# A change to a kernel

A Trainium2 kernel in raw Bass. Each change is traced through the code before it is run; then its result is given, and at the end why.

## The inputs

From the reference program:

~~~python
kernel_name = 'mk_gnn_ffn_d1_gnn_r8_44c12b'
~~~

The reference program's inputs, by name, type and shape:

~~~text
x: float32 [6250, 256]
src: int32 [106250]
dst: int32 [106250]
edge_type_400: int32 [106250]
L0_gnn_rel1: float32 [400, 256]
L0_gnn_W_in1: float32 [256, 256]
L0_gnn_W_out1: float32 [256, 256]
L0_gnn_W_loop1: float32 [256, 256]
L0_gnn_b1: float32 [256]
L0_gnn_rel2: float32 [400, 256]
L0_gnn_W_in2: float32 [256, 256]
L0_gnn_W_out2: float32 [256, 256]
L0_gnn_W_loop2: float32 [256, 256]
L0_gnn_b2: float32 [256]
L0_gnn_res: float32 [1]
L0_gnn_mu_w: float32 [256, 256]
L0_gnn_mu_b: float32 [256]
L0_ffn_Wr: float32 [256, 8]
L0_ffn_br: float32 [8]
L0_ffn_W1: float32 [8, 256, 512]
L0_ffn_b1: float32 [8, 512]
L0_ffn_W2: float32 [8, 512, 256]
L0_ffn_b2: float32 [8, 256]
L0_ffn_gamma: float32 [256]
L0_ffn_beta: float32 [256]
~~~

## The kernel

This version passes the check below. Parts that the changes do not touch are left out, as marked.

~~~python
from contextlib import ExitStack
import concourse.bass as bass
from concourse import mybir
ALU = mybir.AluOpType
ACT = mybir.ActivationFunctionType
F32 = mybir.dt.float32
I32 = mybir.dt.int32
U32 = mybir.dt.uint32
F32R = mybir.dt.float32r
AX_X = mybir.AxisListType.X
ds = bass.ds
P = 128
NODES, DIM = 6250, 256
DC = DIM // P
CHUNK = 2 * P
CHUNKS = -(-NODES // CHUNK)
NODES_PAD = CHUNKS * CHUNK
EDGES = 106250
HALF = EDGES // 2
GROUP = 4
RING = 16
GROUPS_IN_RING = RING // GROUP
TILES_HALF = -(-HALF // (P * RING)) * RING
# ... lines 24 to 30 stand in the diff
assert NODES - 1 + WIN <= ACC_W
FAR = 16384
RELS = 400
TYPE_ROWS = GROUPS // 2
assert TYPE_ROWS <= P
FULL = RELS // P
REST = RELS - FULL * P
RCHUNKS = FULL + 1
assert 0 < REST and 2 * REST <= P
HID = 512
HC = HID // P
EXPERTS = 8
TOP = 2
EPS = 1e-5
DEEP = 4
BUFS = 4
CAPACITY = float(-(-NODES * 5 // (4 * EXPERTS)))
def wait_past(eng, sem, value):
    if not isinstance(value, int) or value > 0:
        eng.wait_ge(sem, value)
# ... lines 51 to 77 left out
    def free(self):
        self.nc.clear_and_free_semaphores(self.sems)
        self.nc.all_engine_barrier()
    def sb(self, name, shape, dt=F32):
        return self.ctx.enter_context(self.nc.sbuf_tensor(f"{self.name}_{name}", shape, dt))
    def ps(self, name, shape, dt=F32):
        return self.ctx.enter_context(self.nc.psum_tensor(f"{self.name}_{name}", shape, dt))
    def sem(self, name):
        self.sems.append(self.nc.alloc_semaphore(f"{self.name}_{name}"))
        return self.sems[-1]
def rows_of(dram, c):
    return dram[ds(c * CHUNK, CHUNK), :].rearrange("(j p) d -> p j d", p=P)
def product(pe, out, a, b, first=True, last=True):
    pe.matmul(out, a[1], b[0], start=first, stop=False)
    pe.matmul(out, a[0], b[1], start=False, stop=False)
    return pe.matmul(out, a[0], b[0], start=False, stop=last)
def phase_setup(nc, K, x, dst_tiles, src_tiles, res, emb, emb_t, types):
    with ExitStack() as ctx:
        s = Scope(nc, ctx, "set")
        dst_i = s.sb("dst_i", [P, TILES], I32)
# ... lines 98 to 110 stand in the diff
        e_t = s.sb("e_t", [P, BUFS, DC, CHUNK])
        stats = s.sb("stats", [P, BUFS, 2, 6])
        mv = s.sb("mv", [P, BUFS, 2, 2])
        rstd = s.sb("rstd", [P, BUFS, 2])
        tr = [s.ps(f"tr{b}", [P, DC, CHUNK]) for b in range(BUFS)]
        dst_in = s.sem("dst_in")
        types_in = s.sem("types_in")
        res_in = s.sem("res_in")
        src_in = s.sem("src_in")
        consts = s.sem("consts")
        zeroed = s.sem("zeroed")
        chain = s.sem("chain")
        reduced = s.sem("reduced")
        x_in = [s.sem(f"x_in{b}") for b in range(BUFS)]
        stats_done = s.sem("stats_done")
        mv_done = s.sem("mv_done")
        rstd_done = s.sem("rstd_done")
        emb_done = s.sem("emb_done")
        tr_done = s.sem("tr_done")
        copied = s.sem("copied")
# ... lines 131 to 134 left out
        def _(sp):
# ... lines 136 to 141 left out
                sp.dma_start(x_rows[:, b], rows_of(x, c)).then_inc(x_in[b], 16)
            def store(c, b, n):
                sp.wait_ge(emb_done, c + 1)
                sp.dma_start(rows_of(emb, c), e_rows[:, b]).then_inc(stored[b], 16)
                sp.wait_ge(copied, c + 1)
                sp.dma_start(emb_t[ds(c, 1)].rearrange("o p f -> p (o f)"),
                             e_t[:, b].rearrange("p k n -> p (k n)")).then_inc(stored[b], 16)
            over_chunks(sp, (0, load), (3, store), ring=BUFS)
            sp.wait_ge(res_in, 16)
            sp.wait_ge(src_in, 16)
            for b in range(BUFS):
                sp.wait_ge(stored[b], 32 * -(-(CHUNKS - b) // BUFS))
        @block.gpsimd
        def _(pool):
            pool.memset(K["ident"][:], 0.0).then_inc(consts, 1)
            pool.memset(K["ones_r"][:].bitcast(F32), 1.0).then_inc(consts, 1)
            pool.iota(K["type_of"][:], [[P, RCHUNKS]], base=0, channel_multiplier=1,
                      allow_small_or_imprecise_dtypes=True).then_inc(consts, 1)
            pool.memset(K["minus_half"][:], -0.5).then_inc(consts, 1)
            pool.memset(K["eps"][:], EPS).then_inc(consts, 1)
# ... lines 162 to 168 stand in the diff
                               base=0, pattern=[[-1, P]], channel_multiplier=1).then_inc(consts, 1)
            pool.wait_ge(chain, 6)
            pool.partition_all_reduce(group_max[:].rearrange("p h g -> p (h g)"),
                                      row_max[:].rearrange("p h g -> p (h g)"), P,
                                      bass.bass_isa.ReduceOp.max).then_inc(reduced, 1)
            def inverse_deviation(c, b, n):
                pool.wait_ge(mv_done, 2 * c + 2)
                wait_past(pool, emb_done, c + 1 - BUFS)
                pool.tensor_tensor(rstd[:, b], mv[:, b, :, 1], K["eps"][:], ALU.add).then_inc(rstd_done, 1)
                pool.wait_ge(rstd_done, 2 * c + 1)
                pool.tensor_tensor(rstd[:, b], rstd[:, b], K["minus_half"][:, 0:2], ALU.pow).then_inc(rstd_done, 1)
            over_chunks(pool, (0, inverse_deviation), ring=BUFS)
        @block.vector
        def _(dve):
            dve.wait_ge(dst_in, 16)
            dve.tensor_copy(K["dst"][:], dst_i[:]).then_inc(chain, 1)
            dve.wait_ge(types_in, 16)
            dve.tensor_copy(K["typ"][0:TYPE_ROWS], types_i[0:TYPE_ROWS]).then_inc(chain, 1)
            dve.wait_ge(chain, 1)
            dve.tensor_scalar(neg[:], K["dst"][:], -1.0, None, ALU.mult).then_inc(chain, 1)
            dve.scalar_tensor_tensor(real[:], K["dst"][:], float(FAR), K["dst"][:],
# ... lines 190 to 196 stand in the diff
                for j in range(2):
                    dve.bn_stats(stats[:, b, j], x_rows[:, b, j]).then_inc(stats_done, 1)
                wait_past(dve, emb_done, c + 1 - BUFS)
                for j in range(2):
                    wait_apart(dve, stats_done, 2 * c + 1 + j, passed)
                    dve.bn_aggr(mv[:, b, j], stats[:, b, j]).then_inc(mv_done, 1)
            def normalize(c, b, n):
                dve.wait_ge(rstd_done, 2 * c + 2)
                wait_past(dve, stored[b], 32 * n)
                wait_past(dve, tr_done, c + 1 - BUFS)
                for j in range(2):
                    ins = dve.tensor_scalar(e_rows[:, b, j], x_rows[:, b, j], mv[:, b, j, 0:1],
                                            rstd[:, b, j:j + 1], ALU.subtract, ALU.mult)
                ins.then_inc(emb_done, 1)
            over_chunks(dve, (0, moments), (1, normalize), ring=BUFS)
# ... lines 212 to 220 stand in the diff
            dve.tensor_copy(K["acc_at"][:], acc_at[:]).then_inc(chain, 1)
            dve.tensor_reduce(span_max[:], span[:], AX_X, ALU.max).then_inc(chain, 1)
            dve.wait_ge(chain, 12)
            dve.tensor_copy(K["span"][:], span_max[:]).then_inc(chain, 1)
            dve.tensor_scalar(K["type_of"][32:64, FULL:], K["type_of"][32:64, FULL:], -32.0, None,
                              ALU.add).then_inc(chain, 1)
            dve.wait_ge(chain, 14)
            dve.tensor_scalar(K["minus_type"][:], K["type_of"][:], -1.0, None, ALU.mult).then_inc(chain, 1)
            dve.tensor_copy(K["ident_r"][:], K["ident"][:]).then_inc(chain, 1)
        @block.tensor
        def _(pe):
            pe.wait_ge(consts, 9)
            def transpose(c, b, n):
                pe.wait_ge(emb_done, c + 1)
                wait_past(pe, copied, c + 1 - BUFS)
                for k in range(DC):
                    for j in range(2):
                        ins = pe.transpose(tr[b][:, k, j * P:(j + 1) * P],
                                           e_rows[:, b, j, k * P:(k + 1) * P], K["ident"][:])
                ins.then_inc(tr_done, 1)
            over_chunks(pe, (0, transpose), ring=BUFS)
        @block.scalar
        def _(act):
            def copy(c, b, n):
                act.wait_ge(tr_done, c + 1)
                wait_past(act, stored[b], 32 * n)
                act.copy(e_t[:, b], tr[b][:]).then_inc(copied, 1)
            def clear(c, b, n):
                for h in range(2):
                    act.copy(K["acc"][:, ds(h * ACC_W + c * CHUNK, CHUNK), :], K["zeros"][:]).then_inc(zeroed, 1)
                act.copy(K["deg"][:, ds(c * CHUNK, CHUNK)], K["zeros"][:, :, 0]).then_inc(zeroed, 1)
            act.wait_ge(consts, 8)
            over_chunks(act, (0, copy), (0, clear), ring=BUFS)
def over_groups(eng, *stages, rolled=False):
    def turn(i, q):
        for lag, stage in stages:
            step = i + (q - lag) // GROUPS_IN_RING
            g = GROUPS_IN_RING * i + q - lag
            if not isinstance(g, int) or 0 <= g < GROUPS:
                stage(g, (q - lag) % GROUPS_IN_RING, step)
    apart = 2 if rolled else STEPS
    for i in range(apart):
        for q in range(GROUPS_IN_RING):
            turn(i, q)
    if rolled:
        with eng.Fori(apart, STEPS) as i:
            for q in range(GROUPS_IN_RING):
                turn(i, q)
    for t in range(max(lag for lag, _ in stages)):
        turn(STEPS + t // GROUPS_IN_RING, t % GROUPS_IN_RING)
def phase_edges(nc, K, layer, nodes, rel):
    first = layer == 0
    with ExitStack() as ctx:
        s = Scope(nc, ctx, f"edge{layer}")
        rel_hi = s.sb("rel_hi", [P, RCHUNKS, DIM], F32R)
        rel_lo = s.sb("rel_lo", [P, FULL, DIM], F32R)
        pick = s.sb("pick", [P, P], F32R)
        hot = s.sb("hot", [P, 2, RCHUNKS, GROUP * P], F32R)
        xg = s.sb("xg", [P, RING, DIM])
# ... lines 280 to 286 stand in the diff
        rg = [s.ps(f"rg{b}", [P, GROUP, DIM]) for b in range(2)]
        typ = [s.ps(f"typ{b}", [P, GROUP * P]) for b in range(2)]
# ... lines 289 to 294 stand in the diff
        picked = s.sem("picked")
        typ_done = s.sem("typ_done")
        gathered = [s.sem(f"gathered{q}") for q in range(GROUPS_IN_RING)]
        hot_done = s.sem("hot_done")
        distances = s.sem("distances")
        hot_act = s.sem("hot_act")
        rel_done = s.sem("rel_done")
        rel_tile = s.sem("rel_tile")
        messages = s.sem("messages")
        hi_done = s.sem("hi_done")
        lo_done = s.sem("lo_done")
        filled = s.sem("filled")
        summed = s.sem("summed")
        sums_copied = s.sem("sums_copied")
        turned = s.sem("turned")
        added = s.sem("added")
        win_step = s.sem("win_step")
        win_selected = s.sem("win_selected")
        win_summed = s.sem("win_summed")
        win_added = s.sem("win_added")
# ... lines 315 to 317 left out
        def _(pool):
            def gather(g, q, i):
                if isinstance(g, int) and g == GROUPS_IN_RING - 1:
                    pool.wait_ge(rel_split, 3)
                for t in range(GROUP):
                    if t < GROUP - 1:
                        wait_past(pool, rel_tile, (GROUP - 1) * (g - 2) + t + 1)
                    else:
                        wait_past(pool, rel_done, g - 1)
                    at = K["src"][:, GROUP * g + t:GROUP * g + t + 1]
                    pool.indirect_dma_start(xg[:, GROUP * q + t, :], None, nodes,
                                            bass.IndirectOffsetOnAxis(ap=at, axis=0)).then_inc(gathered[q], 16)
            over_groups(pool, (0, gather))
        @block.scalar
        def _(act):
            act.dma_start(rel_sb[:, 0:FULL, :], rel[0:FULL * P, :].rearrange("(c p) d -> p c d", p=P))\
               .then_inc(rel_in, 16)
            act.wait_ge(rel_zero, 1)
            for at in (0, 32):
                act.dma_start(rel_sb[at:at + REST, FULL, :], rel[FULL * P:RELS, :]).then_inc(rel_in, 16)
            def high(g, q, i):
                act.wait_ge(messages, g + 1)
                act.copy(m_hi[:, q % 2, :, 0:DIM], rg[q % 2][:]).then_inc(hi_done, 1)
            def distance(g, q, i):
                act.wait_ge(typ_done, g + 1)
                for c in range(HOT_ACT):
                    act.activation(hot[:, q % 2, c], typ[q % 2][:], ACT.Abs,
                                   bias=K["minus_type"][:, c:c + 1]).then_inc(distances, 1)
            def one_hot(g, q, i):
                for c in range(HOT_ACT):
                    act.wait_ge(distances, HOT_ACT * g + c + 1)
                    ins = act.activation(hot[:, q % 2, c], hot[:, q % 2, c].bitcast(F32), ACT.Relu,
# ... lines 350 to 357 stand in the diff
            with act.Else():
                over_groups(act, (0, distance), (2, high), (0, one_hot), rolled=True)
        @block.vector
        def _(dve):
            dve.memset(rel_sb[:, FULL, :], 0.0).then_inc(rel_zero, 1)
            dve.memset(sel[:].bitcast(F32), 0.0).then_inc(filled, 1)
            dve.memset(m_hi[:, :, :, DIM:].bitcast(F32), 0.0).then_inc(filled, 1)
            dve.wait_ge(filled, 2)
            dve.memset(m_hi[:, :, :, DIM:DIM + 1].bitcast(F32), 1.0).then_inc(filled, 1)
            dve.wait_ge(rel_in, 48)
            dve.tensor_copy(rel_hi[:], rel_sb).then_inc(rel_split, 1)
            dve.wait_ge(rel_split, 1)
            dve.tensor_tensor(rel_lo[:], rel_sb[:, 0:FULL, :], rel_hi[:, 0:FULL, :].bitcast(F32),
                              ALU.subtract).then_inc(rel_split, 1)
            dve.tensor_tensor(rel_hi[32:32 + REST, FULL, :], rel_sb[32:32 + REST, FULL, :],
                              rel_hi[32:32 + REST, FULL, :].bitcast(F32), ALU.subtract).then_inc(rel_split, 1)
            def one_hot(g, q, i):
                dve.wait_ge(distances, HOT_ACT * (g + 1))
                for c in range(HOT_ACT, RCHUNKS):
                    ins = dve.tensor_scalar(hot[:, q % 2, c], typ[q % 2][:], K["type_of"][:, c:c + 1], None,
                                            ALU.is_equal)
                ins.then_inc(hot_done, 1)
            def message(g, q, i):
                at = slice(GROUP * q, GROUP * (q + 1))
                dve.wait_ge(gathered[q], 16 * GROUP * (i + 1))
                dve.wait_ge(rel_done, g + 1)
                dve.tensor_tensor(rg[q % 2][:], xg[:, at, :], rg[q % 2][:], ALU.mult).then_inc(messages, 1)
            def low(g, q, i):
                dve.wait_ge(hi_done, g + 1)
                dve.tensor_tensor(m_lo[:, q % 2], rg[q % 2][:], m_hi[:, q % 2, :, 0:DIM].bitcast(F32),
                                  ALU.subtract).then_inc(lo_done, 1)
            def select(out, dst):
                return dve.tensor_tensor(out, K["node_iota"][:].unsqueeze(1).to_broadcast([P, GROUP, WIN]),
                                         dst.unsqueeze(2).to_broadcast([P, GROUP, WIN]), ALU.is_equal)
            def add(b, base, acc_at):
                part = K["acc"][:, ds(acc_at, WIN), :]
                ins = dve.tensor_tensor(part, part, sums_t[b][:, 0:DC, :].rearrange("p k n -> p n k"), ALU.add)
                if first:
                    part = K["deg"][:, ds(base, WIN)]
                    ins = dve.tensor_tensor(part, part, sums_t[b][:, DC, :], ALU.add)
# ... lines 398 to 411 stand in the diff
                def pick_row(g, q, i):
                    if q % 2 == 0:
                        wait_past(dve, typ_done, g)
                        wait_past(dve, picked, 2 * i + q // 2)
# ... lines 416 to 422 stand in the diff
                        dve.tensor_scalar(win_base[:], win_base[:], float(WIN), None, ALU.add).then_inc(win_step, 1)
                        dve.wait_ge(win_step, g * (2 * WINDOWS + 1) + 2 * w + 2)
# ... lines 425 to 431 stand in the diff
                dve.wait_ge(win_added, GROUPS * WINDOWS + 1)
            widest = dve.value_load(K["span"][0:1, 0:1], min_val=0, max_val=2 * FAR)
            with dve.If(widest < WIN):
                short()
            with dve.Else():
                long()
        @block.tensor
        def _(pe):
            pe.wait_ge(rel_split, 3)
            pe.wait_ge(filled, 3)
            def spread_types(g, q, i):
                if isinstance(g, int):
                    row = K["ident_r"][0:TYPE_ROWS, g // 2:g // 2 + 1].to_broadcast([TYPE_ROWS, P])
                else:
                    pe.wait_ge(picked, 2 * i + q // 2 + 1)
                    row = pick[0:TYPE_ROWS, :]
                pe.matmul(typ[q % 2][:], row, K["typ"][0:TYPE_ROWS, q % 2 * GROUP * P:(q % 2 + 1) * GROUP * P],
                          start=True, stop=True).then_inc(typ_done, 1)
            def relation_rows(g, q, i):
                pe.wait_ge(hot_done, g + 1)
                pe.wait_ge(hot_act, g + 1)
                for t in range(GROUP):
                    for c in range(RCHUNKS):
                        for part in (rel_hi, rel_lo) if c < FULL else (rel_hi,):
                            ins = pe.matmul(rg[q % 2][:, t, :], hot[:, q % 2, c, t * P:(t + 1) * P], part[:, c, :],
                                            start=(c == 0 and part is rel_hi), stop=(c == FULL))
                    if t < GROUP - 1:
                        ins.then_inc(rel_tile, 1)
                ins.then_inc(rel_done, 1)
            def short():
# ... lines 462 to 480 stand in the diff
            def long():
                def sum_window(q):
                    for k in range(DC):
# ... lines 484 to 494 stand in the diff
                    wait_apart(pe, lo_done, g + 1, passed)
                    with pe.Fori(0, WINDOWS) as w:
                        pe.wait_ge(win_selected, g * WINDOWS + w + 1)
                        pe.wait_ge(win_added, g * WINDOWS + w + 1)
                        sum_window(q).then_inc(win_summed, 1)
                    pe.wait_ge(win_added, (g + 1) * WINDOWS + 1)
                    pe.sem_inc(summed, 1)
                over_groups(pe, (4, all_windows), (2, relation_rows), (0, spread_types), rolled=True)
            widest = pe.value_load(K["span"][0:1, 0:1], min_val=0, max_val=2 * FAR)
            with pe.If(widest < WIN):
                short()
            with pe.Else():
                long()
def phase_dense(nc, K, layer, prev_t, next_t, next_rows, W_in, W_out, W_loop, b, tail=None):
    first = layer == 0
    with ExitStack() as ctx:
        s = Scope(nc, ctx, f"dense{layer}")
        n_mat = 3 if first else 4
        work = s.sb("work", [P, 2, 2, DC * CHUNK])
        w_raw = work[:].rearrange("p a b f -> p (a b f)")[:, 0:n_mat * DC * DIM]
# ... lines 515 to 570 left out
        def sums(h, c):
            return K["acc"][:, ds(h * ACC_W + c * CHUNK, CHUNK), :]
        def degrees(c):
            return K["deg"][:, ds(c * CHUNK, CHUNK)]
        def part(k, c):
            return K["ln_parts"][:, k, ds(c, 1)].rearrange("p o k n -> p (o k) n")
# ... lines 577 to 579 left out
        def low_part(eng, h, c, b):
            eng.wait_ge(scaled_hi, 2 * c + h + 1)
            wait_past(eng, lin_done, c - 1)
            eng.tensor_tensor(scaled[1][:, b, h], sums(h, c).rearrange("p n k -> p k n"),
                              scaled[0][:, b, h].bitcast(F32), ALU.subtract).then_inc(scaled_lo[h], 1)
        @block.sync
        def _(sp):
# ... lines 587 to 596 left out
            def load(c, b, n, d, m):
                wait_past(sp, h_done, c + 1 - DEEP)
                sp.dma_start(prev[:, d].rearrange("p k n -> p (k n)"),
                             prev_t[ds(c, 1)].rearrange("o p f -> p (o f)")).then_inc(prev_in[d], 16)
# ... lines 601 to 604 left out
            def store_t(c, b, n, d, m):
                sp.wait_ge(h_done, c + 1)
                sp.dma_start(next_t[ds(c, 1)].rearrange("o p f -> p (o f)"),
# ... lines 608 to 627 left out
        def _(pool):
# ... lines 629 to 639 left out
            def add_bias(c, b, n, d, m):
                pool.wait_ge(x_in[b], 16 * (n + 1))
                pool.tensor_tensor(xb[:, b], xb[:, b], mub_sb[:].unsqueeze(1).to_broadcast([P, 2, DIM]),
                                   ALU.add).then_inc(xb_done, 1)
            def inverse_deviation(c, b, n, d, m):
                pool.wait_ge(mv_done, 2 * c + 2)
                wait_past(pool, rows_done, c - 1)
                pool.tensor_tensor(rstd[:, b], mv[:, b, :, 1], K["eps"][:], ALU.add).then_inc(rstd_done, 1)
                pool.wait_ge(rstd_done, 2 * c + 1)
                pool.tensor_tensor(rstd[:, b], rstd[:, b], K["minus_half"][:, 0:2], ALU.pow).then_inc(rstd_done, 1)
            def columns_low(c, b, n, d, m):
                pool.wait_ge(cols_done, copies(c))
                pool.wait_ge(cols_hi, c + 1)
                pool.tensor_tensor(part(1, c), cols, part(0, c).bitcast(F32),
# ... lines 654 to 661 left out
        def _(dve):
# ... lines 663 to 665 left out
            def scale(c, b, n, d, m):
# ... lines 667 to 669 left out
                for h in range(2):
                    dve.tensor_tensor(sums(h, c), sums(h, c), degrees(c).unsqueeze(2).to_broadcast([P, CHUNK, DC]),
# ... lines 672 to 676 left out
            def residual(c, b, n, d, m):
                dve.wait_ge(tanh_done, DC * c + DC)
                dve.scalar_tensor_tensor(h_t[:, b], h_t[:, b], K["res"][:, 0:1], prev[:, d], ALU.mult,
                                         ALU.add).then_inc(h_done, 1)
            def moments(c, b, n, d, m):
                dve.wait_ge(mu_done, c + 1)
                dve.wait_ge(xb_done, c + 1)
                dve.tensor_tensor(x2[:, b], xb[:, b], mu[b][:], ALU.add).then_inc(x2_done, 1)
# ... lines 685 to 690 left out
            def normalize(c, b, n, d, m):
# ... lines 692 to 694 left out
                for j in range(2):
                    ins = dve.tensor_scalar(rows[:, b, j], x2[:, b, j], mv[:, b, j, 0:1], rstd[:, b, j:j + 1],
                                            ALU.subtract, ALU.mult)
                ins.then_inc(rows_done, 1)
# ... lines 699 to 710 left out
        def _(pe):
            pe.wait_ge(w_split, 2)
            def linear(c, b, n, d, m):
# ... lines 714 to 717 left out
                for o in range(DC):
# ... lines 719 to 722 left out
                    for h in range(2):
                        for k in range(DC):
                            ins = product(pe, lin[b][:, o, :], [v[:, h, k, cols] for v in w],
                                          [v[:, b, h, k] for v in scaled], False, h == 1 and k == DC - 1)
                ins.then_inc(lin_done, 1)
            def to_rows(c, b, n, d, m):
                pe.wait_ge(h_done, c + 1)
                wait_past(pe, rows_done, c - 1)
                for j in range(2):
                    for k in range(DC):
                        ins = pe.transpose(tr[b][:, j, k * P:(k + 1) * P], h_t[:, b, k, j * P:(j + 1) * P],
                                           K["ident"][:])
                ins.then_inc(tr_done, 1)
            def project(c, b, n, d, m):
                pe.wait_ge(h_lo, c + 1)
                wait_past(pe, x2_done, c - 1)
                for j in range(2):
                    for k in range(DC):
                        ins = product(pe, mu[b][:, j, :], [v[:, k, j * P:(j + 1) * P] for v in h_parts],
                                      [v[:, 3, k, :] for v in w], k == 0, k == DC - 1)
                ins.then_inc(mu_done, 1)
            def to_columns(c, b, n, d, m):
                pe.wait_ge(rows_done, c + 1)
                wait_past(pe, cols_hi, c - 1)
                for k in range(DC):
                    for j in range(2):
                        ins = pe.transpose(tr[b][:, k, j * P:(j + 1) * P], rows[:, b, j, k * P:(k + 1) * P],
                                           K["ident"][:])
                ins.then_inc(tr_done, 1)
# ... lines 752 to 756 left out
        def _(act):
            def first_high(c, *place):
                if isinstance(c, int) and c == 0:
                    scaled_high(c, *place)
                    act.wait_ge(w_in, 16 * (n_mat + (1 if first else 2)))
                    act.copy(w[0][:].rearrange("p a c m -> p (a c m)"), w_raw).then_inc(w_split, 1)
            def previous_high(c, b, n, d, m):
                act.wait_ge(prev_in[d], 16 * (m + 1))
                wait_past(act, lin_done, c - 1)
                act.copy(prev_parts[0][:, b], prev[:, d]).then_inc(prev_hi, 1)
            def scaled_high(c, b, n, d, m):
                for h in range(2):
                    wait_apart(act, scaled_done, 2 * c + h + 1, act_passed)
                    act.copy(scaled[0][:, b, h], sums(h, c).rearrange("p n k -> p k n")).then_inc(scaled_hi, 1)
# ... lines 771 to 773 left out
            def h_high(c, b, n, d, m):
                act.wait_ge(h_done, c + 1)
                wait_past(act, mu_done, c)
                act.copy(h_parts[0][:], h_t[:, b]).then_inc(h_hi, 1)
            def clear(c, b, n, d, m):
                for h in range(2):
                    wait_apart(act, scaled_lo[h], c + 1, act_passed)
                    act.copy(K["acc"][:, ds(h * ACC_W + c * CHUNK, CHUNK), :], K["zeros"][:]).then_inc(cleared, 1)
# ... lines 782 to 790 left out
            def copy_rows(c, b, n, d, m):
                act.wait_ge(tr_done, c + 1)
                wait_past(act, rows_out[b], 16 * n)
                act.copy(rows[:, b], tr[b][:]).then_inc(rows_done, 1)
            def copy_columns(c, b, n, d, m):
# ... lines 796 to 799 left out
                for k in range(DC):
                    act.activation(cols[:, k, 0:real], tr[b][:, k, 0:real], ACT.Copy,
                                   accum_out=K["node_sums"][:, k, ds(c, 1)]).then_inc(cols_done, 1)
                    if not whole:
                        act.copy(cols[:, k, real:], tr[b][:, k, real:]).then_inc(cols_done, 1)
                act.copy(part(0, c), tr[b][:]).then_inc(cols_hi, 1)
# ... lines 806 to 811 left out
def phase_ffn(nc, K, x2_dram, xl_dram, W1, b1, W2, b2, gamma, beta, out):
    with ExitStack() as ctx:
        s = Scope(nc, ctx, "ffn")
        U = TOP * HC
        area = K["in_deg"][:]
        used = 0
        def carve(*shape, part):
# ... lines 819 to 822 left out
            at = part[:, used:used + size]
            used += size
            names = " ".join("abc"[:len(shape)])
            return at.rearrange(f"p ({names}) -> p {names}", **dict(zip("abc", shape[:-1])))
        w1 = [carve(TOP, DC, HID, part=area) for _ in range(2)]
        w2 = [carve(TOP, HC, DIM, part=area), s.sb("w2_lo", [P, TOP, HC, DIM], F32R)[:]]
# ... lines 829 to 831 left out
        w2_raw = carve(TOP, HC, DIM, part=work)
        w1_raw = carve(TOP, DC, HID, part=work)
        used = 0
        y = carve(2, 2, DIM, part=work)
        o = carve(2, 2, DIM, part=work)
        full = carve(2, U // 2, CHUNK, part=work)
# ... lines 838 to 862 left out
        shifted = s.sem("shifted")
# ... lines 864 to 890 left out
        def _(sp):
# ... lines 892 to 894 left out
            chosen = [sp.value_load(top_i[0:1, k:k + 1], min_val=0, max_val=EXPERTS - 1) for k in range(TOP)]
            for k, e in enumerate(chosen):
                sp.dma_start(w1_raw[:, k], W1[ds(e, 1)].rearrange("o (c p) f -> p (o c) f", p=P)).then_inc(w1_in[k], 16)
                sp.dma_start(b1_sb[:, k], b1[ds(e, 1)].rearrange("o (c p) -> p (o c)", p=P),
                             allow_slow_non_contiguous=True).then_inc(b1_in, 16)
            for k, e in enumerate(chosen):
                sp.dma_start(w2_raw[:, k], W2[ds(e, 1)].rearrange("o (c p) d -> p (o c) d", p=P)).then_inc(experts_in, 16)
                sp.dma_start(b2_sb[:, k], b2[ds(e, 1)].rearrange("o d -> (o d)").partition_broadcast(P)).then_inc(experts_in, 16)
# ... lines 903 to 913 left out
        def _(pool):
            pool.wait_ge(small_in, 32)
            pool.wait_ge(weighted, 4)
            def add_bias(c, b, n):
                pool.wait_ge(rows_in[b], 32 * (n + 1))
                pool.tensor_tensor(xl[:, b], xl[:, b], affine[:, 2].unsqueeze(1).to_broadcast([P, 2, DIM]),
                                   ALU.add).then_inc(biased, 1)
                pool.tensor_tensor(x2[:, b], x2[:, b], affine[:, 1].unsqueeze(1).to_broadcast([P, 2, DIM]),
                                   ALU.add).then_inc(biased, 1)
            def inverse_deviation(c, b, n):
                pool.wait_ge(mv_done, 2 * c + 2)
                wait_past(pool, z_done, 2 * c - 2)
                pool.tensor_tensor(rstd[:, b], mv[:, b, :, 1], K["eps"][:], ALU.add).then_inc(rstd_done, 1)
# ... lines 927 to 930 left out
        def _(dve):
            links = 0
            def link(ins):
                nonlocal links
                links += 1
                ins.then_inc(routed, 1)
                dve.wait_ge(routed, links)
            link(dve.tensor_reduce(mean[:], K["node_sums"][:], AX_X, ALU.add))
            link(dve.tensor_scalar(mean[:], mean[:], 1.0 / NODES, None, ALU.mult))
            dve.tensor_copy(mean_b, mean[:].unsqueeze(2).to_broadcast([P, DC, P])).then_inc(mean_ready, 1)
            dve.wait_ge(logits_done, 1)
            link(dve.tensor_tensor(lg[:], route[:, 0:EXPERTS], K["br"][:], ALU.add))
            def softmax(turn):
                link(dve.tensor_reduce(one[:, 0:1], lg[:], AX_X, ALU.max))
                dve.tensor_scalar(lg[:], lg[:], one[:, 0:1], None, ALU.subtract).then_inc(shifted, 1)
                dve.wait_ge(exp_done, turn)
                link(dve.tensor_reduce(one[:, 1:2], ex[:], AX_X, ALU.add))
# ... lines 948 to 957 left out
            dve.tensor_tensor(lg[:, 0:1], top[:, 1:2], top[:, 0:1], ALU.subtract).then_inc(shifted, 1)
            dve.wait_ge(exp_done, 3)
            link(dve.tensor_scalar(one[:, 3:4], ex[:, 0:1], 1.0, None, ALU.add))
# ... lines 961 to 970 left out
            dve.scalar_tensor_tensor(affine[:, 2], b2_sb[:, 1], w_top[:, 1:2], affine[:, 2], ALU.mult,
                                     ALU.add).then_inc(weighted, 1)
# ... lines 973 to 976 left out
            def low(half):
                def stage(c, b, n):
                    dve.wait_ge(hid_hi, 2 * c + half + 1)
                    at = slice(half * U // 2, (half + 1) * U // 2)
                    dve.tensor_tensor(hid[1][:, b, at], full[:, half], hid[0][:, b, at].bitcast(F32),
                                      ALU.subtract).then_inc(hid_lo, 1)
                return stage
            def moments(c, b, n):
                dve.wait_ge(down_done, c + 1)
                dve.wait_ge(biased, 2 * c + 2)
                dve.tensor_tensor(y[:, b], down[b][:], xl[:, b], ALU.add).then_inc(y_done, 1)
# ... lines 988 to 993 left out
            def finish(c, b, n):
# ... lines 995 to 999 left out
                dve.tensor_tensor(y[:, b], y[:, b], affine[:, 0].unsqueeze(1).to_broadcast([P, 2, DIM]),
# ... lines 1001 to 1003 left out
                dve.tensor_tensor(o[:, b], y[:, b], x2[:, b], ALU.add).then_inc(o_done, 1)
            over_chunks(dve, (2, moments), (0, low(0)), (2, finish), (0, low(1)), (0, w2_low))
        @block.tensor
        def _(pe):
            pe.wait_ge(mean_ready, 1)
            for k in range(DC):
                ins = pe.matmul(route[:, 0:EXPERTS], mean_b[:, k], K["wr"][:, k], start=(k == 0), stop=(k == DC - 1))
            ins.then_inc(logits_done, 1)
            def widen(c, b, n):
                for u in range(U):
# ... lines 1014 to 1016 left out
                    for k in range(DC):
                        ins = product(pe, up[u % 4][:, 0:CHUNK],
                                      [w[:, u // HC, k, (u % HC) * P:(u % HC + 1) * P] for w in w1],
                                      [K["ln_parts"][:, part, ds(c, 1), k].rearrange("p o n -> p (o n)") for part in range(2)],
                                      k == 0, k == DC - 1)
                    ins.then_inc(up_done, 1)
            def narrow(c, b, n):
# ... lines 1024 to 1027 left out
                for j in range(2):
                    for u in range(U):
                        ins = product(pe, down[b][:, j, :], [h[:, b, u, j * P:(j + 1) * P] for h in hid],
                                      [w[:, u // HC, u % HC] for w in w2],
                                      u == 0, u == U - 1)
                ins.then_inc(down_done, 1)
            over_chunks(pe, (0, widen), (1, narrow))
        @block.scalar
        def _(act):
            for turn in range(2):
                act.wait_ge(shifted, turn + 1)
                act.activation(ex[:], lg[:], ACT.Exp).then_inc(exp_done, 1)
            act.wait_ge(shifted, 3)
            act.activation(ex[:, 0:1], lg[:, 0:1], ACT.Exp).then_inc(exp_done, 1)
            for k in range(TOP):
                act.wait_ge(w1_in[k], 16)
                act.copy(w1[0][:, k], w1_raw[:, k]).then_inc(w1_hi, 1)
            act.wait_ge(b1_in, 16 * TOP)
            def w2_high(c, *place):
                if isinstance(c, int) and c == 0:
                    act.wait_ge(weighted, 2)
                    act.copy(w2[0], w2_raw).then_inc(w2_split, 1)
# ... lines 1050 to 1058 left out
            def high(half):
                def stage(c, b, n):
                    act.wait_ge(gelu_done, U * c + (half + 1) * U // 2)
                    wait_past(act, down_done, c - 1)
                    act.copy(hid[0][:, b, half * U // 2:(half + 1) * U // 2], full[:, half]).then_inc(hid_hi, 1)
                return stage
            over_chunks(act, (0, gelu(0)), (0, high(0)), (0, gelu(1)), (0, high(1)), (0, w2_high))
def build(nc, a, out):
# ... lines 1067 to 1069 left out
    h_t = nc.dram_tensor("h_t", [CHUNKS, P, DC * CHUNK], F32, kind="Internal").ap()
    x2 = nc.dram_tensor("x2", [NODES_PAD, DIM], F32, kind="Internal").ap()
    xl = nc.dram_tensor("xl", [NODES_PAD, DIM], F32, kind="Internal").ap()
    with ExitStack() as ctx:
        K = {}
        def keep(name, shape, dt=F32):
            K[name] = ctx.enter_context(nc.sbuf_tensor(name, shape, dt))
        for name, shape, alias, alias_shape in (("acc", [P, 2 * ACC_W, DC], "ln_parts", [P, 2, CHUNKS, DC, CHUNK]),
                                                ("deg", [P, ACC_W], "in_deg", [P, ACC_W])):
            at = -(-nc.sbuf_base // 32) * 32
            keep(name, shape)
            K[alias] = nc.alloc_sbuf_tensor_at(alias, alias_shape, F32R, offset=at)
            assert nc.sbuf_base == at + 4 * shape[1] * (shape[2] if len(shape) == 3 else 1)
        keep("ident", [P, P])
        keep("ones_r", [P, P], F32R)
        keep("ident_r", [P, P], F32R)
        keep("type_of", [P, RCHUNKS])
        keep("minus_type", [P, RCHUNKS])
        keep("minus_half", [P, 2])
        keep("eps", [P, 2])
        keep("zeros", [P, CHUNK, DC])
        keep("node_iota", [P, WIN])
        keep("res", [P, 1])
# ... lines 1093 to 1100 stand in the diff
            phase_edges(nc, K, 0, emb, a["L0_gnn_rel1"])
            phase_dense(nc, K, 0, emb_t, h_t, h, a["L0_gnn_W_in1"], a["L0_gnn_W_out1"], a["L0_gnn_W_loop1"],
                        a["L0_gnn_b1"])
            phase_edges(nc, K, 1, h, a["L0_gnn_rel2"])
        keep("wr", [P, DC, EXPERTS])
        keep("br", [P, EXPERTS])
        phase_dense(nc, K, 1, h_t, None, None, a["L0_gnn_W_in2"], a["L0_gnn_W_out2"], a["L0_gnn_W_loop2"],
                    a["L0_gnn_b2"], (a["x"], a["L0_gnn_mu_w"], a["L0_gnn_mu_b"], x2, xl, a["L0_ffn_Wr"],
                                          a["L0_ffn_br"]))
        phase_ffn(nc, K, x2, xl, *(a["L0_ffn_" + n] for n in ("W1", "b1", "W2", "b2", "gamma", "beta")),
                  out)
def kernel(**inputs):
    import numpy as np
    from concourse import bacc
    from concourse.bass_utils import run_bass_kernel_spmd
    arrays = {n: np.ascontiguousarray(v) for n, v in inputs.items()}
    def by_tiles(v, fill):
        out = np.full((2, TILES_HALF * P), fill, v.dtype)
        out[:, :HALF] = v.reshape(2, HALF)
        return out.reshape(TILES, P)
# ... lines 1121 to 1125 left out
    arrays["dst"] = np.ascontiguousarray(by_tiles(arrays["dst"], FAR).T)
# ... lines 1127 to 1135 left out
~~~

## The check

Each version is built for the chip and then run in the instruction-level simulator with its race detector on. The run must end, and the outputs must be finite and agree with the reference within bounds. A version can fail by a data race, a semaphore race, a deadlock, NaN or inf, wrong values, a read of memory that it has not written, or a refusal by the build. The simulator fills memory that was never written with NaN and refuses most reads of bytes that still belong to an earlier tile.

## Change 1, to the kernel above

~~~diff
--- before.py
+++ after.py
@@ -24,7 +24,9 @@
 TILES = 2 * TILES_HALF
 GROUPS = TILES // GROUP
 STEPS = TILES // RING
-WIN = 64
+WIN = 80
+PAIRS = GROUPS // 2
+assert PAIRS % 2 == 0 and GROUPS_IN_RING == 4
 HOT_ACT = 2
 WINDOWS = -(-NODES // WIN)
 ACC_W = NODES_PAD
@@ -98,13 +100,13 @@
         neg = s.sb("neg", [P, TILES])
         types_i = s.sb("types_i", [P, 2 * GROUP * P], I32)
         real = s.sb("real", [P, TILES])
-        row_max = s.sb("row_max", [P, 2, GROUPS])
-        group_max = s.sb("group_max", [P, 2, GROUPS])
+        row_max = s.sb("row_max", [P, 2, PAIRS])
+        group_max = s.sb("group_max", [P, 2, PAIRS])
         gmin = group_max[:, 0]
         gmax = group_max[:, 1]
-        half_at = s.sb("half_at", [P, GROUPS])
-        acc_at = s.sb("acc_at", [P, GROUPS])
-        span = s.sb("span", [P, GROUPS])
+        half_at = s.sb("half_at", [P, PAIRS])
+        acc_at = s.sb("acc_at", [P, PAIRS])
+        span = s.sb("span", [P, PAIRS])
         span_max = s.sb("span_max", [P, 1])
         x_rows = s.sb("x_rows", [P, BUFS, 2, DIM])
         e_rows = s.sb("e_rows", [P, BUFS, 2, DIM])
@@ -162,7 +164,7 @@
             pool.memset(K["zeros"][:], 0.0).then_inc(consts, 1)
             pool.iota(K["node_iota"][:], [[1, WIN]], base=0, channel_multiplier=0,
                       allow_small_or_imprecise_dtypes=True).then_inc(consts, 1)
-            pool.iota(half_at[:], [[ACC_W, 2], [0, GROUPS // 2]], base=0, channel_multiplier=0,
+            pool.iota(half_at[:], [[ACC_W, 2], [0, PAIRS // 2]], base=0, channel_multiplier=0,
                       allow_small_or_imprecise_dtypes=True).then_inc(consts, 1)
             pool.wait_ge(consts, 8)
             pool.affine_select(out=K["ident"][:], in_=K["ident"][:], compare_op=ALU.not_equal, fill=1.0,
@@ -190,7 +192,7 @@
                                      ALU.is_lt, ALU.mult).then_inc(chain, 1)
             dve.wait_ge(chain, 4)
             for h, v in enumerate((neg, real)):
-                dve.tensor_reduce(row_max[:, h], v[:].rearrange("p (g t) -> p g t", t=GROUP), AX_X,
+                dve.tensor_reduce(row_max[:, h], v[:].rearrange("p (g t) -> p g t", t=2 * GROUP), AX_X,
                                   ALU.max).then_inc(chain, 1)
             def moments(c, b, n):
                 dve.wait_ge(x_in[b], 16 * (n + 1))
@@ -212,9 +214,9 @@
             dve.wait_ge(reduced, 1)
             dve.wait_ge(consts, 9)
             dve.tensor_tensor(span[:], gmax, gmin, ALU.add).then_inc(chain, 1)
-            dve.tensor_tensor(K["dst_rel"][:].rearrange("p (g t) -> p g t", t=GROUP),
-                              K["dst"][:].rearrange("p (g t) -> p g t", t=GROUP),
-                              gmin.unsqueeze(2).to_broadcast([P, GROUPS, GROUP]), ALU.add).then_inc(chain, 1)
+            dve.tensor_tensor(K["dst_rel"][:].rearrange("p (g t) -> p g t", t=2 * GROUP),
+                              K["dst"][:].rearrange("p (g t) -> p g t", t=2 * GROUP),
+                              gmin.unsqueeze(2).to_broadcast([P, PAIRS, 2 * GROUP]), ALU.add).then_inc(chain, 1)
             dve.tensor_tensor(acc_at[:], half_at[:], gmin, ALU.subtract).then_inc(chain, 1)
             dve.tensor_copy(K["half_at"][:], half_at[:]).then_inc(chain, 1)
             dve.wait_ge(chain, 10)
@@ -280,7 +282,7 @@
         rel_sb = xg[:, RING - RCHUNKS:RING, :]
         m_hi = s.sb("m_hi", [P, 2, GROUP, DIM + 2], F32R)
         m_lo = s.sb("m_lo", [P, 2, GROUP, DIM], F32R)
-        sel = s.sb("sel", [P, GROUPS_IN_RING, (GROUP + 1) * WIN], F32R)
+        sel = s.sb("sel", [P, 2, (2 * GROUP + 1) * WIN], F32R)
         sums_sb = s.sb("sums_sb", [WIN, 2, DIM + 2])
         shifted = s.sb("shifted", [P, GROUP])
         win_base = s.sb("win_base", [P, 1])
@@ -289,6 +291,9 @@
         small = [s.ps(f"small{b}", [P, 512]) for b in range(2)]
         sums = [v[:, 0:DIM + 2] for v in small]
         sums_t = [v[:, 512 - (DC + 1) * WIN:].rearrange("p (k n) -> p k n", n=WIN) for v in small]
+        def sel_at(q, t, width):
+            at = (q % 2 * GROUP + t) * WIN
+            return sel[:, q // 2, at:at + width]
         rel_zero = s.sem("rel_zero")
         rel_in = s.sem("rel_in")
         rel_split = s.sem("rel_split")
@@ -350,8 +355,9 @@
                                          bias=1.0, scale=-1.0)
                 ins.then_inc(hot_act, 1)
             def copy_sums(g, q, i):
-                act.wait_ge(summed, g + 1)
-                act.copy(sums_sb[:, q % 2], sums[q % 2][0:WIN, :]).then_inc(sums_copied, 1)
+                if q % 2 == 1:
+                    act.wait_ge(summed, g // 2 + 1)
+                    act.copy(sums_sb[:, q // 2], sums[q // 2][0:WIN, :]).then_inc(sums_copied, 1)
             widest = act.value_load(K["span"][0:1, 0:1], min_val=0, max_val=2 * FAR)
             with act.If(widest < WIN):
                 over_groups(act, (0, distance), (2, high), (0, one_hot), (3, copy_sums))
@@ -398,14 +404,17 @@
                 return ins
             def short():
                 def one_window(g, q, i):
-                    select(sel[:, q, 0:GROUP * WIN].rearrange("p (t n) -> p t n", n=WIN),
+                    select(sel_at(q, 0, GROUP * WIN).rearrange("p (t n) -> p t n", n=WIN),
                            K["dst_rel"][:, ds(GROUP * g, GROUP)])
                 def add_window(g, q, i):
-                    half_at = 0 if g < GROUPS // 2 else ACC_W
-                    acc_at = dve.value_load(K["acc_at"][0:1, ds(g, 1)], min_val=half_at, max_val=half_at + ACC_W - WIN)
-                    dve.wait_ge(turned, g + 1)
-                    wait_past(dve, added, g)
-                    add(q % 2, acc_at - half_at, acc_at).then_inc(added, 1)
+                    if q % 2 == 0:
+                        return
+                    p = g // 2
+                    half_at = 0 if p < PAIRS // 2 else ACC_W
+                    acc_at = dve.value_load(K["acc_at"][0:1, p:p + 1], min_val=half_at, max_val=half_at + ACC_W - WIN)
+                    dve.wait_ge(turned, p + 1)
+                    wait_past(dve, added, p)
+                    add(q // 2, acc_at - half_at, acc_at).then_inc(added, 1)
                 over_groups(dve, (2, message), (2, one_window), (4, add_window), (2, low), (0, one_hot))
             def long():
                 dve.sem_inc(win_added, 1)
@@ -416,7 +425,7 @@
                         dve.tensor_copy(pick[0:TYPE_ROWS], K["ident"][0:TYPE_ROWS, ds(2 * i + q // 2, 1)]
                                         .to_broadcast([TYPE_ROWS, P])).then_inc(picked, 1)
                 def all_windows(g, q, i):
-                    half_at = dve.value_load(K["half_at"][0:1, ds(g, 1)], min_val=0, max_val=ACC_W)
+                    half_at = dve.value_load(K["half_at"][0:1, ds(2 * i + q // 2, 1)], min_val=0, max_val=ACC_W)
                     dve.memset(win_base[:], -float(WIN)).then_inc(win_step, 1)
                     with dve.Fori(0, WINDOWS) as w:
                         dve.wait_ge(win_step, g * (2 * WINDOWS + 1) + 2 * w + 1)
@@ -425,7 +434,8 @@
                         dve.tensor_scalar(shifted[:], K["dst"][:, ds(GROUP * g, GROUP)], win_base[:, 0:1], None,
                                           ALU.subtract).then_inc(win_step, 1)
                         dve.wait_ge(win_step, g * (2 * WINDOWS + 1) + 2 * w + 3)
-                        select(sel[:, q, 0:GROUP * WIN].rearrange("p (t n) -> p t n", n=WIN), shifted[:]).then_inc(win_selected, 1)
+                        select(sel_at(q, 0, GROUP * WIN).rearrange("p (t n) -> p t n", n=WIN),
+                               shifted[:]).then_inc(win_selected, 1)
                         dve.wait_ge(win_summed, g * WINDOWS + w + 1)
                         add(0, w * WIN, half_at + w * WIN).then_inc(win_added, 1)
                 over_groups(dve, (0, pick_row), (2, message), (2, low), (0, one_hot), (3, all_windows), rolled=True)
@@ -462,19 +472,22 @@
                 def one_window(g, q, i):
                     pe.wait_ge(lo_done, g + 1)
                     for t in range(GROUP):
-                        lhs = sel[:, q, t * WIN:t * WIN + P]
-                        pe.matmul(sums[q % 2][:], lhs, m_hi[:, q % 2, t, :], start=(t == 0), stop=False)
-                        ins = pe.matmul(sums[q % 2][:, 0:DIM], lhs, m_lo[:, q % 2, t, :], start=False,
-                                        stop=(t == GROUP - 1))
-                    ins.then_inc(summed, 1)
+                        lhs = sel_at(q, t, P)
+                        pe.matmul(sums[q // 2][:], lhs, m_hi[:, q % 2, t, :], start=(q % 2 == 0 and t == 0), stop=False)
+                        ins = pe.matmul(sums[q // 2][:, 0:DIM], lhs, m_lo[:, q % 2, t, :], start=False,
+                                        stop=(q % 2 == 1 and t == GROUP - 1))
+                    if q % 2 == 1:
+                        ins.then_inc(summed, 1)
                 def turn_over(g, q, i):
-                    pe.wait_ge(sums_copied, g + 1)
+                    if q % 2 == 0:
+                        return
+                    pe.wait_ge(sums_copied, g // 2 + 1)
                     for k in range(DC):
-                        ins = pe.transpose(sums_t[q % 2][:, k, :], sums_sb[:, q % 2, k * P:(k + 1) * P],
+                        ins = pe.transpose(sums_t[q // 2][:, k, :], sums_sb[:, q // 2, k * P:(k + 1) * P],
                                            K["ident"][0:WIN, 0:WIN])
                     if first:
-                        ins = pe.transpose(sums_t[q % 2][:, DC, :],
-                                           sums_sb[:, q % 2, DIM:DIM + 1].to_broadcast([WIN, P]),
+                        ins = pe.transpose(sums_t[q // 2][:, DC, :],
+                                           sums_sb[:, q // 2, DIM:DIM + 1].to_broadcast([WIN, P]),
                                            K["ident"][0:WIN, 0:WIN])
                     ins.then_inc(turned, 1)
                 over_groups(pe, (4, one_window), (2, relation_rows), (0, spread_types), (4, turn_over))
@@ -484,11 +497,11 @@
                         for part in (m_hi, m_lo):
                             for t in range(GROUP):
                                 ins = pe.matmul(sums_t[0][:, k, :], part[:, q % 2, t, k * P:(k + 1) * P],
-                                                sel[:, q, t * WIN:(t + 1) * WIN], start=(part is m_hi and t == 0),
+                                                sel_at(q, t, WIN), start=(part is m_hi and t == 0),
                                                 stop=(part is m_lo and t == GROUP - 1))
                     if first:
                         for t in range(GROUP):
-                            ins = pe.matmul(sums_t[0][:, DC, :], K["ones_r"][:], sel[:, q, t * WIN:(t + 1) * WIN],
+                            ins = pe.matmul(sums_t[0][:, DC, :], K["ones_r"][:], sel_at(q, t, WIN),
                                             start=(t == 0), stop=(t == GROUP - 1))
                     return ins
                 def all_windows(g, q, i):
@@ -1093,8 +1106,8 @@
         keep("node_sums", [P, DC, CHUNKS])
         with ExitStack() as edge_tables:
             for name, shape, dt in (("dst", [P, TILES], F32), ("dst_rel", [P, TILES], F32),
-                                    ("acc_at", [P, GROUPS], I32),
-                                    ("half_at", [P, GROUPS], I32), ("span", [P, 1], I32),
+                                    ("acc_at", [P, PAIRS], I32),
+                                    ("half_at", [P, PAIRS], I32), ("span", [P, 1], I32),
                                     ("src", [P, TILES], I32), ("typ", [P, 2 * GROUP * P], F32R)):
                 K[name] = edge_tables.enter_context(nc.sbuf_tensor(name, shape, dt))
             phase_setup(nc, K, a["x"], a["dst"], a["src"], a["L0_gnn_res"], emb, emb_t, a["edge_type_400"])
~~~

### Trace

1. Hunks in diff order.
- Constants: WIN 64 to 80; PAIRS = GROUPS // 2, with an assert.
- Setup tables: row_max, group_max, half_at, acc_at and span shrink to PAIRS columns. The iota pattern becomes [[ACC_W, 2], [0, PAIRS // 2]].
- Setup reductions and dst_rel: regrouped at t = 2 * GROUP.
- Edge phase: sel goes from four slots of 5*WIN to two slots of 9*WIN, with the helper sel_at.
- copy_sums, add_window, turn_over: act only for odd q, with semaphores summed, sums_copied, turned and added counted per pair and PSUM bank q // 2.
- one_window on the tensor queue: accumulates both groups of a pair in one bank.
- Long path: half_at indexed by pair; sel read through sel_at.
- K tables acc_at and half_at: PAIRS columns.

2. Constants. HALF = 53125, and 53125/2048 rounds up to 26, so TILES_HALF = 416, TILES = 832, GROUPS = 208, STEPS = 52, PAIRS = 104. PAIRS is even and GROUPS_IN_RING is 4, so the new assert holds. CHUNKS = 25 and NODES_PAD = ACC_W = 6400. The kept assert `NODES - 1 + WIN <= ACC_W` gives 6249 + 80 = 6329. WINDOWS = 79 and 79 * 80 = 6320, inside 6400.

3. Setup shapes. The iota writes 2 * 52 = 104 elements, as half_at has. The reduce views 832 as 104 by 8, output 104. The broadcast of gmin is [P, 104, 8] against 832 elements. No increment on chain was added or removed, so its waits keep their counts. Could a pair consist only of pads, making gmin equal -FAR? Each half holds 53248 slots with 123 pads at the end, and a pair holds 1024, so each pair has real edges. A pair does not cross halves, since 208 groups split into 104 per half, an even number.

4. PSUM columns. `sums` uses columns 0 to 257. `sums_t` starts at 512 - 3 * 80 = 272 and holds 240. No overlap, and both stay in one 2 KiB bank. The edge phase uses 4 banks for rg, 2 for typ and 2 for small, which is 8. The transposes take an [80, 128] input with an 80 by 80 identity and write [128, 80]; WIN = 80 partitions of sums_sb are written by `act.copy(sums_sb[:, q // 2], sums[q // 2][0:WIN, :])`. Legal.

5. Accumulation in a pair. For g = 0, start is true at t = 0; for g = 1 start is false throughout and stop comes at t = 3. Between them turn_over(0) returns at `if q % 2 == 0`, so no other start touches bank 0. The Trainium skill's PSUM page says a second start in the same bank and quadrants clears the first group's bits; turn_over(1) does start in bank 0, but only after one_window(1) has closed the group and sums_copied reached 1. Pair 1 uses bank 1. The accumulation itself is sound.

6. Bank reuse. Pair 2 (g = 4) restarts bank 0. The vector queue reads sums_t of pair 0 in add_window(1), at vector turn 5. The matmul of g = 4 waits for lo_done 5, from low(4) at vector turn 6, after that add. Closed by `pe.wait_ge(lo_done, g + 1)` and the strict FIFO of the vector queue.

7. Deadlock. copy_sums(1) sits in scalar turn 4 and waits for summed 1, from tensor turn 5. That turn's one_window(1) needs lo_done 2, hence hi_done 2 from scalar turn 3. The tensor turns before it need hot_act up to 3 (relation_rows(2)) and sums_copied 0, all from earlier scalar turns. At the last pair, p = 103 wants summed 104 and 104 increments exist. No cycle.

8. sel, widths. sel_at(q, t, P) starts at (q % 2 * 4 + t) * 80 and spans 128. Odd q, t = 3: 560 to 687, inside 720; columns 640 to 719 are the zero pad from `dve.memset(sel[:].bitcast(F32), 0.0)`, waited on by `pe.wait_ge(filled, 3)`. Odd q is fine. Even q, t = 3: 240 to 367. Columns 320 to 367 are no pad now: they are the start of the odd group's region, since `select(sel_at(q, 0, GROUP * WIN)...)` at odd q writes 320 to 639 of the same slot. Before the change each q had its own spare WIN columns there.

9. Is that read ordered against that write? Take g = 0, g + 1 = 1. The vector queue runs message(0), one_window(0), low(0), one_hot(2) in turn 2, then message(1), one_window(1) in turn 3. The tensor queue runs relation_rows(1) in turn 3, spread_types(3), then one_window(0) at the head of turn 4. Its only wait is lo_done 1, from low(0), which precedes the write in the vector queue; so the write need not be done when the read starts. low(1), giving lo_done 2, would prove it done, but that is awaited only by one_window(1).

10. The opposite order: must the vector queue wait for the read? Before select(1) come the waits of message(1): gathered[1] and `dve.wait_ge(rel_done, g + 1)`, that is 2. rel_done 2 is raised by relation_rows(1), issued before one_window(0) on the tensor queue. The gather waits concern rel_tile and rel_done of still earlier groups. add_window in turns 2 and 3 does nothing yet. So the write needs nothing that follows the read. Neither direction has an edge.

11. A middle trip, g = 100 (q = 0, slot 0). The matmul t = 3 of one_window(100) needs lo_done 101. select(101) follows rel_done 102, raised in tensor turn 103; the read is in tensor turn 104. add_window(99) in vector turn 103 comes after select(101) within the turn, so its turned wait comes too late; add_window(98) does nothing; add_window(97), from turn 101, wants turned 49, from tensor turn 101. No edge again. The last even group, 206, repeats this against select(207).

12. Consequence in values. The extra 48 stationary columns produce output partitions 80 to 127 of sums, and only rows 0 to 79 are copied, so a mixed read does not reach the results. The sel bytes read are finite, since the memset covers all of sel. The fault is the unordered access itself.

13. Is the short path taken? `widest < WIN` depends on the data, and the lines sorting the edges are left out. An average of 17 edges per node gives about 60 nodes for 1024 edges if sorted by dst, under 80, and the widening of WIN to 80 fits that. In the long path sel_at(q, t, WIN) reads exactly 80 columns per tile, so the overhang is absent there.

14. Long path, briefly: half_at index 2 * i + q // 2 equals g // 2, at most 103. Matches the table.

15. Weighing. Values, counts, PSUM groups and bounds close. One fault stands: the tensor queue's 128-wide stationary read at even q, t = 3, columns 320 to 367 of sel, runs unordered with the vector queue's select of the odd group. It occurs in each pair on the likely path, and a race detector should report it at the first pair. The remaining doubt is whether the detector sees these two accesses and whether the short path is the one run.

Verdict before the run: it fails with a data race (chance of passing: 11 in 100).

### Result

The version failed with a data race.

~~~text
RaceCondition: Single-core race (core 0)
READ(edge0_sel) without proper synchronization with prior op WRITE(edge0_sel) which is DVE instruction #184, but this READ is only synchronized with DVE instructions through #180.
Prior Instruction I-6462 : DVE TensorTensor out=[dt.float32r@edge0_sel_set+320:[[1440, 128], [1, 320]]] in=[dt.float32@node_iota_set:[[80, 128], [0, 4], [1, 80]], dt.float32@dst_rel_set+4:[[832, 128], [1, 4], [0, 80]]] op=AluOpType.is_equal 
Current Instruction I-11734 :  PE Matmult out=[dt.float32@edge0_small0_set:[[512, 128], [1, 258]]] in=[dt.float32r@edge0_m_hi_set+774:[[2064, 128], [1, 258]], dt.float32r@edge0_sel_set+240:[[1440, 128], [1, 128]]] start_tensor_calc=False stop_tensor_calc=False tile_size=(128, 128) tile_position=(0, 0) 
~~~

## Trying a fix

Steps 8 and 9 found this. DVE's write covers `sel` columns 320 to 639 for g = 1; PE's stationary read at +240, width 128, ends at 367. PE has only synchronized through #180, not #184. Each group needs its own 48-column overhang; a wait would merely order needless sharing.

~~~diff
--- before.py
+++ after.py
@@ -283,5 +283,5 @@
         m_hi = s.sb("m_hi", [P, 2, GROUP, DIM + 2], F32R)
         m_lo = s.sb("m_lo", [P, 2, GROUP, DIM], F32R)
-        sel = s.sb("sel", [P, 2, (2 * GROUP + 1) * WIN], F32R)
+        sel = s.sb("sel", [P, 2, 2 * (GROUP * WIN + P - WIN)], F32R)
         sums_sb = s.sb("sums_sb", [WIN, 2, DIM + 2])
         shifted = s.sb("shifted", [P, GROUP])
@@ -293,5 +293,5 @@
         sums_t = [v[:, 512 - (DC + 1) * WIN:].rearrange("p (k n) -> p k n", n=WIN) for v in small]
         def sel_at(q, t, width):
-            at = (q % 2 * GROUP + t) * WIN
+            at = q % 2 * (GROUP * WIN + P - WIN) + t * WIN
             return sel[:, q // 2, at:at + width]
         rel_zero = s.sem("rel_zero")
~~~

Even groups now write 0 to 319 and read to 367; odd groups write 368 to 687 and read to 735, inside 736. The memset still fills both pads, and all users go through `sel_at`. SBUF grows by 16 columns per slot, 128 bytes per partition, about 960 below the usable total by the printed tables. Slot reuse is ordered by rel_done. The main doubt is a second race that the first one hid. Chance of passing: 88 in 100.

The patched version passed the check.

The pass confirms that the overlap was the fault and that no second one appears in this check; the patched version was not run on a chip. The patch cures it and adds no wait. The two groups of a pair still share a row, now with a pad for each: 736 columns in place of 720. By the printed tables about 960 bytes were free before the patch, about 832 after it. Narrowing the even t = 3 read to `WIN` columns is another place, untested; neither hunk was tested alone.

## Why change 1 failed

A read and a write of the same bytes on two queues need an edge in one direction, even where the values read are discarded. Before the change no edge between neighbouring groups was needed for this read: each q had a row of `(GROUP + 1) * WIN` columns, and at WIN = 64 the 128-wide read at t = 3 ended exactly with that row's own zero pad.

On a chip (not run) the checker alone should object: the product is `lhsT.T @ rhs`, so the stray columns reach only output partitions 80 to 127, while `sums[q // 2][0:WIN, :]` copies 0 to 79.

The trace in hindsight. The verdict before the run was right. Steps 8, 9 and 10 decided it, and they hold: the first found the shared columns, the other two that neither direction has an edge. Recounted: 368 columns needed per q, lo_done 1, rel_done 2, pair 48 wanting turned 49. Step 13 guessed from the left-out edge sort that the short path runs; the message settles it, since a 258-column matmul into `edge0_small0` with a 128-wide stationary belongs to the short path. It also settles step 15's doubt whether the detector would see the pair. Step 12, that no copied value changes, was tested by neither run: the first stopped at the race, and the patched version no longer has the mixed read.

To carry over. When slots that had their own padding are merged into one row, check for every slot what a fixed-width read past the slot's end now covers, and which wait orders that read against each write of the neighbour that it can meet. An edge in either direction is enough for each such pair.
